# A change to a kernel

A Trainium2 kernel in raw Bass. Each change is traced through the code before it is run; then its result is given, and at the end why.

## The inputs

From the reference program:

~~~python
kernel_name = 'mk_sandwich_d1_jaxref_r4_343e3b'
_drawn_inputs = setup_inputs
def setup_inputs(seed: int=0):
    np.random.seed(seed)
    _w = jnp.asarray
    def _L0_attn_setup():
        import jax, jax.numpy as jnp
        import numpy as np
        H = 16
        G = 4
        THETA = 10000.0
        def _rope(x, cos, sin):
            x0 = x[..., ::2]
            x1 = x[..., 1::2]
            r0 = x0 * cos - x1 * sin
            r1 = x0 * sin + x1 * cos
            return jnp.stack([r0, r1], axis=-1).reshape(x.shape)
        key = jax.random.key(seed)
        ks = jax.random.split(key, 5)
        B, S, D = (2, 512, 256)
        return {'x': jax.random.normal(ks[0], (B, S, D), jnp.float32), 'Wq': jax.random.normal(ks[1], (D, D), jnp.float32) * 0.02, 'Wk': jax.random.normal(ks[2], (D, D // G), jnp.float32) * 0.02, 'Wv': jax.random.normal(ks[3], (D, D // G), jnp.float32) * 0.02, 'Wo': jax.random.normal(ks[4], (D, D), jnp.float32) * 0.02}
    _L0_attn_in = _L0_attn_setup()
    def _L0_ffn_setup():
        import jax, jax.numpy as jnp
        import numpy as np
        THRESH_FACTOR = 0.7
        def ternary_quantize(w):
            delta = THRESH_FACTOR * jnp.mean(jnp.abs(w))
            return jnp.where(w > delta, 1.0, jnp.where(w < -delta, -1.0, 0.0)).astype(w.dtype)
        key = jax.random.key(seed)
        k1, k2, k3 = jax.random.split(key, 3)
        B, S, D_IN, D_OUT = (8, 1024, 256, 256)
        inp = {'input': jax.random.normal(k1, (B, S, D_IN), dtype=jnp.float32), 'weight': jax.random.normal(k2, (D_OUT, D_IN), dtype=jnp.float32) * (1.0 / np.sqrt(D_IN)), 'alpha': jnp.ones((1,), dtype=jnp.float32), 'bias': jax.random.normal(k3, (D_OUT,), dtype=jnp.float32) * (1.0 / np.sqrt(D_IN))}
        return inp
    _L0_ffn_in = _L0_ffn_setup()
    _d = {'L0_attn_x': _L0_attn_in['x'], 'L0_attn_Wq': _L0_attn_in['Wq'], 'L0_attn_Wk': _L0_attn_in['Wk'], 'L0_attn_Wv': _L0_attn_in['Wv'], 'L0_attn_Wo': _L0_attn_in['Wo'], 'L0_ffn_weight': _L0_ffn_in['weight'], 'L0_ffn_alpha': _L0_ffn_in['alpha'], 'L0_ffn_bias': _L0_ffn_in['bias']}
    _x0 = _d['L0_attn_x']
    _d['L0_attn_x'] = jax.random.normal(jax.random.fold_in(jax.random.key(seed), 1), (8, 1024, 256), dtype=_x0.dtype)
    del _x0
    return _d
def setup_inputs(seed=0):
    import zlib
    import numpy as np
    out = dict(_drawn_inputs(seed))
    spreads = {}
    factors = {'L0_attn_Wq': 3.738, 'L0_attn_Wk': 3.697, 'L0_ffn_bias': 8.0}
    for name, (base, spread) in spreads.items():
        noise = np.random.default_rng([zlib.crc32(name.encode()), seed]).standard_normal(out[name].shape)
        drawn = base * np.exp(spread * noise) if base else spread * noise
        out[name] = jnp.asarray(drawn.astype(out[name].dtype))
    for name, factor in factors.items():
        out[name] = (out[name] * factor).astype(out[name].dtype)
    return out
~~~

## The kernel

This version passes the check below. Parts that the changes do not touch are left out, as marked.

~~~python
import concourse.bass as bass
from concourse import mybir
from contextlib import ExitStack
F32 = mybir.dt.float32
BF16 = mybir.dt.bfloat16
ALU = mybir.AluOpType
ACT = mybir.ActivationFunctionType
AX = mybir.AxisListType
P = 128
B, S, D = 8, 1024, 256
H, HKV = 16, 4
G = H // HKV
HD = D // H
NPAIR = HD // 2
HALF = S // 2
KT = S // P
ST = HALF // P
DT = D // P
EPS = 1e-5
THETA = 10000.0
SCALE = float(D) ** -0.5
THRESH = 0.7
QPARTS = (0, 0, 1, 1, 0, 2)
KPARTS = (0, 1, 0, 1, 2, 0)
NBLK = len(QPARTS)
KROWS = NBLK * HD
MROWS = 2
RING = 3
PSLOTS = 4
LAG = 2
STEPS = HKV * KT
LEAD = 12
TURN = (-LEAD) % KT + 1
LAST = B - 1
NGROUP = 2 * HKV
VCOLS = 32
PRO = {11: [("XT", 0, 0), ("XT", 1, 0)], 12: [("XT", 0, 1), ("XT", 1, 1)],
       13: [("K", 0)], 14: [("K", 1)], 17: [("Q", 0, 0)], 18: [("Q", 0, 1)], 19: [("V",)]}
PRO1 = {5: [("Q", 1, 0)], 6: [("Q", 1, 1)]}
PRO1_LEAD = {4 - LEAD: [("Q", 1, 0)], 5 - LEAD: [("Q", 1, 1)]}
EPI = {3: [("OT", 3)], 7: [("ONT", 0), ("ONT", 1)], 8: [("WO", 0)], 9: [("WO", 1)],
       21: [("HT", 0), ("HT", 1)], 22: [("FF", 0)], 23: [("FF", 1)]}
OWN = {12: [("OT", 0)], 20: [("OT", 1)], 28: [("OT", 2)]}
X_MOM, A_MOM = (0, 1, 2, 5, 6, 7, 8, 8), (9, 10, 12, 13)
Y_MOM, F_MOM = (16, 17, 18, 18), (26, 27, 28, 29)
DIVIDE = {4: 3, 15: 0, 23: 1, 31: 2}
X_NORM, A_NORM, Y_NORM, BIAS, F_NORM = 9, 14, 19, 24, 30
K_ROT, Q_ROT, Q1_ROT = 16, 20, 7
K_SPLIT, Q_SPLIT, Q1_SPLIT = (17, 19, 21, 22), (5, 6, 6, 8, 8, 9), (20, 21, 22, 22, 23, 24)
Q_ROT0, Q_SPLIT0 = 23, (24, 25, 26, 27, 28, 29)
K_STAGE = 23
Q_LOAD = 10
ROT_OPS = (3, 6, 6)
ROT_ALL = sum(ROT_OPS)
SPLIT_OPS = (4, 6, 6)
SPLIT_ALL = sum(SPLIT_OPS)
class Half:
    def __init__(self, b, qc, scores=True, maxima=STEPS, turned=range(1, HKV + 1), pro=None, pro1=None,
                 epi=None, base=0, first=0, steps=STEPS, load_x=None, flush=True):
        self.b, self.qc = b, qc
        self.scores = scores
        self.maxima = maxima
        self.turned = turned
        self.pro = pro
        self.pro1 = pro1
        self.epi = epi
        self.base = base
# ... lines 68 to 70 left out
        self.flush = flush
        self.alone = not scores and not maxima
        self.very_first = scores and not flush
        self.group0 = b * NGROUP + qc * HKV
        self.place = {}
        n = 0
        for s in self.steps:
            if scores:
# ... lines 79 to 85 left out
    def turns(self, s):
        return s % KT == TURN and s // KT + 1 in self.turned
    def jobs(self, s):
        out = [("MT", s // KT)] if self.turns(s) else []
        if self.pro is not None:
            out += PRO.get(s, [])
        if self.pro1 is not None:
            out += (PRO1 if self.scores else PRO1_LEAD).get(s, [])
        if self.epi is not None:
            out += EPI.get(s, [])
        if self.scores:
            out += OWN.get(s, [])
        return out
    def done(self, *job):
        return self.base + self.place[job] + 1
def sandwich_kernel(nc, x, wq, wk, wv, wo, wf, alpha, bias, rope_q, rope_k, out):
    ctx = ExitStack()
    with ctx:
        def sb(name, shape, dt):
            return ctx.enter_context(nc.sbuf_tensor(name, shape, dt))
        def sem(name):
            return ctx.enter_context(nc.semaphore(name))
# ... lines 108 to 113 left out
        v_next = sb("v_next", [P, KT, HKV * HD], F32)
        v_cols = sb("v_cols", [P, HKV, KT, VCOLS], F32)
# ... lines 116 to 123 left out
        cs_q = sb("cs_q", [P, 2, S], F32)
        cs_k = sb("cs_k", [P, 2, HALF], F32)
        heads = sb("heads", [P, 2, HALF], F32)
        turned = sb("turned", [P, 2, ST, P], F32)
        inv_sum = sb("inv_sum", [P, 2, ST, G], F32)
        attn = sb("attn", [P, ST, D], F32)
        actT = sb("actT", [P, DT, HALF], F32)
        act = sb("act", [P, ST, D], F32)
        res = sb("res", [P, ST, D], F32)
# ... lines 133 to 137 left out
        wo_sb = sb("wo_sb", [P, DT, D], F32)
# ... lines 139 to 141 left out
        wfT = sb("wfT", [P, DT, D], F32)
# ... lines 143 to 147 left out
        ident = sb("ident", [P, P], F32)
        ident_h = sb("ident_h", [P, P], BF16)
        m_half = sb("m_half", [P, KT], F32)
        def stats(name, n):
            return (sb(f"{name}_bn", [P, n, 6], F32), sb(f"{name}_mv", [P, n, 2], F32),
                    sb(f"{name}_nm", [P, n], F32), sb(f"{name}_ve", [P, n], F32),
                    sb(f"{name}_rs", [P, n], F32))
        st_x, st_a, st_y, st_f = stats("sx", KT), stats("sa", ST), stats("sy", ST), stats("sf", ST)
        ring = ctx.enter_context(nc.psum_tensor("ring", [P, RING, 512], F32))
        smax = ctx.enter_context(nc.psum_tensor("smax", [P, 2, 2, 512], F32))
        pv = ctx.enter_context(nc.psum_tensor("pv", [P, 512], F32))
        passed = sem("passed")
        proj_loaded = sem("proj_loaded")
        late_loaded = sem("late_loaded")
        consts = sem("consts")
# ... lines 163 to 167 left out
        ring_full = sem("ring_full")
        ring_read = sem("ring_read")
# ... lines 170 to 172 left out
        max_loaded = sem("max_loaded")
        pv_step = sem("pv_step")
        heads_read = sem("heads_read")
        v_ready = sem("v_ready")
        x_mom = sem("x_mom")
        a_mom = sem("a_mom")
        y_mom = sem("y_mom")
# ... lines 180 to 187 left out
        q_loaded = [sem("q_loaded0"), sem("q_loaded1")]
        k_staged = sem("k_staged")
        k_loaded = [sem(f"k_loaded{g}") for g in range(HKV)]
        normed = sem("normed")
        stored = sem("stored")
        def schedule(half, eng, prepare=None):
            h = Half(0, 0, scores=False, maxima=0, turned=(), pro=0, flush=False)
            half(h)
            at = h.count
            if prepare:
                prepare(at)
            h = Half(0, 0, scores=False, turned=(0,), base=at, first=-LEAD, steps=0,
                     load_x=1, pro1=0, flush=False)
            half(h)
            at += h.count
            h = Half(0, 0, pro=1, base=at, flush=False)
            half(h)
            at += h.count
            n1 = Half(0, 1, pro1=0, epi=(0, 0)).count
            n0 = Half(0, 0, pro=0, epi=(0, 0)).count
            with eng.Fori(0, B - 2) as b:
                base = b * (n1 + n0) + at
                half(Half(b, 1, pro1=b + 1, epi=(b, 0), base=base, load_x=b + 2))
                half(Half(b + 1, 0, pro=b + 2, epi=(b, 1), base=base + n1))
            at += (B - 2) * (n1 + n0)
            h = Half(B - 2, 1, pro1=LAST, epi=(B - 2, 0), base=at)
            half(h)
            at += h.count
            h = Half(LAST, 0, epi=(B - 2, 1), base=at)
            half(h)
            at += h.count
            h = Half(LAST, 1, epi=(LAST, 0), maxima=STEPS - LEAD, turned=range(1, HKV), base=at)
            half(h)
            at += h.count
            h = Half(B, 0, scores=False, maxima=0, turned=(), epi=(B - 1, 1), base=at)
            half(h)
        def at_least(eng, s, value):
            if not isinstance(value, int) or value > 0:
                eng.wait_ge(s, value)
        def root(eng, st, n, mom, norm, nth):
            _, _, _, ve, rs = st
            eng.wait_ge(mom, (nth + 1) * (2 * n + 2))
            eng.tensor_tensor(rs[:, :], ve[:, :], m_half[:, 0:n], ALU.pow).then_inc(norm, 1)
        def normalise(eng, dst, src, st, n, norm, nth, per):
            _, _, nm, _, rs = st
            eng.wait_ge(norm, RAISED + nth * per + 1)
            eng.sem_inc(passed, 1)
            for t in range(n):
                eng.tensor_scalar(dst[:, t, :], src[:, t, :], nm[:, t:t + 1], rs[:, t:t + 1],
                                  ALU.add, ALU.mult).then_inc(norm, 1)
        def rotate_k(eng, h):
            own, other = rot_in[:, 0, 0, :], rot_in[:, 0, 1, :]
            eng.wait_ge(ring_read, h.done("K", 1))
            at_least(eng, rot_step, h.pro * ROT_ALL)
            eng.tensor_tensor(rot_mul[:, 0, :], own, cs_k[:, 0, :], ALU.mult).then_inc(rot_step, 1)
            eng.tensor_tensor(rot_mul[:, 1, :], other, cs_k[:, 1, :], ALU.mult).then_inc(rot_step, 1)
            eng.wait_ge(rot_step, h.pro * ROT_ALL + 2)
            at_least(eng, parts_step, h.pro * SPLIT_ALL)
            eng.tensor_tensor(rot_out[:, 0, :], rot_mul[:, 0, :], rot_mul[:, 1, :],
                              ALU.add).then_inc(rot_step, 1)
        def rotate_q(eng, h, row, a):
# ... lines 249 to 254 left out
            eng.tensor_tensor(rot_mul[:, 1, :], odd, cs[:, 1, :], ALU.mult).then_inc(rot_step, 1)
            eng.tensor_tensor(rot_mul[:, 2, :], even, cs[:, 1, :], ALU.mult).then_inc(rot_step, 1)
            eng.tensor_tensor(rot_mul[:, 3, :], odd, cs[:, 0, :], ALU.mult).then_inc(rot_step, 1)
            eng.wait_ge(rot_step, before + 4)
            eng.wait_ge(parts_step, row * SPLIT_ALL + sum(SPLIT_OPS[:a + 1]))
# ... lines 260 to 263 left out
        def norm_attention(eng, nth):
            normalise(eng, act, act, st_a, ST, a_norm, nth, ST + 2)
            eng.wait_ge(a_norm, RAISED + nth * (ST + 2) + ST + 1)
            eng.wait_ge(res_loaded, (nth + 1) * 16)
            eng.tensor_tensor(res[:, :, :], res[:, :, :], act[:, :, :], ALU.add).then_inc(a_norm, 1)
        def add_bias(eng, h):
            eng.wait_ge(ring_read, h.done("FF", 1))
            for t in range(ST):
                eng.tensor_tensor(act[:, t, :], act[:, t, :], bias_sb[:, :], ALU.add).then_inc(biased, 1)
        def norm_forward(eng, nth):
            normalise(eng, act, act, st_f, ST, f_norm, nth, ST + 2)
            eng.wait_ge(f_norm, RAISED + nth * (ST + 2) + ST + 1)
            eng.tensor_tensor(res[:, :, :], res[:, :, :], act[:, :, :], ALU.add).then_inc(f_norm, 1)
        def roots(eng, h, s):
            if h.pro is not None and s == X_NORM:
                root(eng, st_x, KT, x_mom, x_norm, h.pro)
            if h.epi is not None:
                nth = h.epi[0] * 2 + h.epi[1]
                for at, st, mom, norm in ((A_NORM, st_a, a_mom, a_norm), (Y_NORM, st_y, y_mom, y_norm),
                                          (F_NORM, st_f, f_mom, f_norm)):
                    if s == at:
                        root(eng, st, ST, mom, norm, nth)
        def between(eng, h, s):
            if h.pro is not None:
                if s == X_NORM:
                    normalise(eng, x_in, x_in, st_x, KT, x_norm, h.pro, KT + 1)
                if s == K_ROT:
                    rotate_k(eng, h)
                if s == (Q_ROT0 if h.alone else Q_ROT):
                    rotate_q(eng, h, h.pro, 0)
            if h.pro1 is not None and s == (Q1_ROT if h.scores else 6 - LEAD):
                rotate_q(eng, h, h.pro1, 1)
            if h.epi is not None:
                nth = h.epi[0] * 2 + h.epi[1]
                if s == A_NORM:
                    norm_attention(eng, nth)
                if s == Y_NORM:
                    normalise(eng, act, res, st_y, ST, y_norm, nth, ST + 1)
                if s == BIAS:
                    add_bias(eng, h)
                if s == F_NORM:
                    norm_forward(eng, nth)
        block = ctx.enter_context(nc.Block())
        @block.sync
        def _(eng):
# ... lines 309 to 318 left out
            def load_q(b, qc):
                before = b * SPLIT_ALL + sum(SPLIT_OPS[:1 + qc])
                for part, ready in ((0, 1), (1, 4), (2, 6)):
                    eng.wait_ge(parts_step, before + ready)
                    for blk, eo in [(m, eo) for m in range(NBLK) if QPARTS[m] == part for eo in range(2)]:
                        r = blk * HD + eo * NPAIR
                        eng.dma_start(q_rows[r:r + NPAIR, qc, :, :],
                                      q_parts[:, part, eo, qc, :]).then_inc(q_loaded[qc], 16)
            def stage_k(b):
                for g in range(HKV):
                    at_least(eng, k_loaded[g], b * 16)
                eng.sem_inc(passed, 1)
                place_k(b, k_next)
            def place_k(b, dst):
                for part, ready in ((0, 1), (1, 3), (2, 4)):
                    eng.wait_ge(parts_step, b * SPLIT_ALL + ready)
                    for blk, a in [(m, a) for m in range(NBLK) if KPARTS[m] == part for a in range(2)]:
                        eng.dma_start(dst[blk * HD:(blk + 1) * HD, :, a * HALF:(a + 1) * HALF],
                                      k_parts[a * P // 2:(a + 1) * P // 2, part, :]).then_inc(k_staged, 16)
            def take_k(b, g):
                eng.wait_ge(k_staged, (b + 1) * 16 * 2 * NBLK)
                eng.dma_start(k_rows[0:KROWS, g, :], k_next[:, g, :]).then_inc(k_loaded[g], 16)
            def load_res(b, qc):
                eng.wait_ge(stored, RAISED + (b * 2 + qc) * 16)
                eng.dma_start(res[:, :, :], x[bass.ds(b, 1), qc * HALF:(qc + 1) * HALF, :]
                              .rearrange("a (t p) d -> p (a t) d", p=P)).then_inc(res_loaded, 16)
            def half(h):
                if h.load_x is not None:
                    eng.wait_ge(ring_full, h.base)
                    eng.sem_inc(passed, 1)
                    eng.dma_start(x_in[:, :, :], x[bass.ds(h.load_x, 1), :, :]
                                  .rearrange("a (t p) d -> p (a t) d", p=P)).then_inc(x_loaded, 16)
                if h.epi is not None:
                    load_res(*h.epi)
                if h.scores or h.flush:
                    eng.wait_ge(ring_full, h.base)
                    eng.sem_inc(passed, 1)
                if h.scores and h.qc == 0 and h.flush:
                    load_q(h.b, 1)
                    take_k(h.b, HKV - 1)
                for s in h.steps:
                    if s == Q_LOAD and h.scores and h.pro1 is not None:
                        load_q(h.pro1, 0)
                    if s == Q_LOAD and h.very_first:
                        load_q(0, 1)
                    if h.turns(s):
                        nxt = h.qc * HKV + s // KT + 1
                        qc, g = nxt // HKV % 2, nxt % HKV
                        eng.wait_ge(ring_read, h.done("MT", s // KT))
                        eng.dma_start(q_rows[KROWS:KROWS + MROWS, qc, g * G:(g + 1) * G, :],
                                      max_rows[:, nxt % 2, :]).then_inc(max_loaded, 16)
                    if h.scores and h.qc == 1 and s % KT == 0 and s > 0 and h.b is not LAST:
                        eng.wait_ge(ring_full, h.done("ST", s - 1, G - 1))
                        take_k(h.b + 1, s // KT - 1)
                    if h.pro is not None and s == K_STAGE:
                        if h.alone:
                            place_k(0, k_rows)
                        else:
                            stage_k(h.pro)
                    if h.epi is not None and s == STEPS - 1:
                        eb, eq = h.epi
                        eng.wait_ge(f_norm, RAISED + (eb * 2 + eq + 1) * (ST + 2))
                        eng.dma_start(out[bass.ds(eb, 1), eq * HALF:(eq + 1) * HALF, :]
                                      .rearrange("a (t p) d -> p (a t) d", p=P), res[:, :, :])\
                           .then_inc(stored, 16)
                if h.alone and h.pro is not None:
                    load_q(0, 0)
                    eng.wait_ge(k_staged, 16 * 2 * NBLK)
                    for g in range(HKV):
                        eng.sem_inc(k_loaded[g], 16)
# ... lines 389 to 391 left out
        def _(eng):
            for s in (x_norm, a_norm, y_norm, f_norm):
                eng.sem_inc(s, RAISED)
            eng.memset(ident[:, :], 0.0).then_inc(consts, 1)
            eng.memset(ident_h[:, :], 0.0).then_inc(consts, 1)
            eng.wait_ge(consts, 2)
            for m in (ident, ident_h):
                eng.affine_select(out=m[:, :], in_=m[:, :], compare_op=ALU.not_equal, fill=1.0, base=0,
                                  pattern=[[-1, P]], channel_multiplier=1).then_inc(consts, 1)
            eng.memset(ones[:, :], 1.0).then_inc(consts, 1)
            eng.memset(m_half[:, :], -0.5).then_inc(consts, 1)
            eng.wait_ge(consts, 6)
            eng.memset(k_rows[KROWS:KROWS + MROWS, :, :], -1.0).then_inc(consts, 1)
            eng.wait_ge(consts, 7)
            eng.memset(v_cols[:, :, :, :], 0.0).then_inc(consts, 1)
            eng.wait_ge(consts, 8)
            eng.memset(v_cols[:, :, :, HD:HD + 1], 1.0).then_inc(consts, 1)
            eng.wait_ge(consts, CONSTS)
            def take_v(h, b, g):
                eng.sem_inc(passed, 1)
                eng.tensor_copy(v_cols[:, g, :, 0:HD], v_next[:, :, g * HD:(g + 1) * HD])\
                   .then_inc(v_ready, 1)
            def half(h):
                for s in h.steps:
                    if h.scores and h.flush and h.qc == 0 and s == 3:
                        eng.wait_ge(pv_step, h.group0 * KT)
                        take_v(h, h.b, HKV - 1)
                    if h.scores and h.qc == 1 and s % KT == 3 and s > KT and h.b is not LAST:
                        g = s // KT - 1
                        eng.wait_ge(pv_step, (h.group0 + g + 1) * KT)
                        take_v(h, h.b + 1, g)
                    if h.alone and h.pro is not None and s == K_ROT:
                        eng.wait_ge(ring_read, h.done("V"))
                        for g in range(HKV):
                            take_v(h, 0, g)
                    roots(eng, h, s)
                    if not h.alone:
                        between(eng, h, s)
            def prepare(at):
                eng.wait_ge(proj_loaded, 5 * 16)
                eng.wait_ge(late_loaded, 4 * 16)
            schedule(half, eng, prepare)
        @block.scalar
        def _(eng):
            def prepare(at):
                eng.wait_ge(late_loaded, 4 * 16)
                eng.activation(wf_neg[:, :, :], wf_in[:, :, :], ACT.Abs, accum_out=abs_sum[:, :])\
                   .then_inc(abs_done, 1)
                eng.wait_ge(w_prep, WP_TURNED)
                eng.activation(wfT[:, 0, :], ring[:, 0, 0:D], ACT.Copy).then_inc(abs_done, 1)
                eng.activation(wfT[:, 1, :], ring[:, 0, D:2 * D], ACT.Copy).then_inc(abs_done, 1)
            def move(dst, src):
                eng.activation(dst, src, ACT.Copy).then_inc(ring_read, 1)
            def half(h):
                n = 0
                for s in h.steps:
                    if s % KT == LAG and ((s > LAG and h.scores) or (s == LAG and h.flush)):
                        read_heads(h, s // KT - 1)
                    if h.scores:
                        step = h.group0 * KT + s
                        at_least(eng, pv_step, step - PSLOTS + 1)
                        for j in range(G):
                            eng.wait_ge(ring_full, h.done("ST", s, j))
                            eng.activation(probs[:, s % PSLOTS, j, :], ring[:, n % RING, :], ACT.Exp,
                                           scale=SCALE).then_inc(ring_read, 1)
                            n += 1
                    for job in h.jobs(s):
                        kind, a = job[0], job[1:]
                        src = ring[:, n % RING, :]
                        eng.wait_ge(ring_full, h.done(*job))
                        if kind == "MT":
                            par = (a[0] + 1) % 2
                            at_least(eng, max_loaded, (h.group0 + a[0]) * 16)
                            move(max_rows[:, par, :], src[0:MROWS * G * ST, 0:P // 2].bitcast(BF16))
                        elif kind == "XT":
                            move(xT[:, a[0], a[1] * HALF:(a[1] + 1) * HALF], src)
                        elif kind == "K":
                            at_least(eng, rot_step, (h.pro - 1) * ROT_ALL + 2)
                            move(rot_in[:, 0, a[0], :], src)
                        elif kind == "Q":
                            row = h.pro1 if a[0] else h.pro
                            at_least(eng, rot_step, row * ROT_ALL + (7 if a[0] else -2))
                            move(rot_in[:, 1, a[1], :], src)
                        elif kind == "V":
                            at_least(eng, v_ready, h.pro * HKV)
                            move(v_next[:, :, :].rearrange("p t n -> p (t n)"), src)
                        elif kind == "OT":
                            nth = h.group0 + (a[0] if a[0] < 3 else -1)
                            at_least(eng, normed, (nth - 1) * 2)
                            move(turned[:, a[0] % 2, :, :].rearrange("p t n -> p (t n)"), src)
                        elif kind in ("ONT", "HT"):
                            move(actT[:, a[0], :], src)
                        elif kind == "WO":
                            eng.wait_ge(f_norm, RAISED + (h.epi[0] * 2 + h.epi[1]) * (ST + 2))
                            move(act[:, 2 * a[0]:2 * a[0] + 2, :].rearrange("p t n -> p (t n)"), src)
                        elif kind == "FF":
                            move(act[:, 2 * a[0]:2 * a[0] + 2, :].rearrange("p t n -> p (t n)"), src)
                        n += 1
            def read_heads(h, g):
                nth = h.group0 + g
                eng.wait_ge(pv_step, (nth + 1) * KT)
                eng.activation(heads[:, g % 2, :], pv[:, :], ACT.Copy).then_inc(heads_read, 1)
            schedule(half, eng, prepare)
        @block.tensor
        def _(eng):
            eng.wait_ge(consts, CONSTS)
            def prepare(at):
                eng.wait_ge(ring_read, at)
                eng.wait_ge(abs_done, 1)
                eng.matmul(ring[:, 1, 0:1], ones[:, :], abs_sum[:, :], start=True, stop=True)\
                   .then_inc(w_prep, 1)
                eng.wait_ge(w_prep, WP_TURNED - 1)
                for dt in range(DT):
                    for ot in range(DT):
                        mm = eng.transpose(ring[:, 0, dt * D + ot * P:dt * D + (ot + 1) * P],
                                           wf_tern[:, ot, dt * P:(dt + 1) * P], ident[:, :])
                mm.then_inc(w_prep, 1)
                eng.wait_ge(abs_done, 3)
            def maxima(h, g, unit):
# ... lines 511 to 539 left out
            def half(h):
                n = 0
                for s in h.steps:
# ... lines 543 to 558 left out
                    for job in h.jobs(s):
# ... lines 560 to 575 left out
                        elif kind == "K":
                            if h.alone and a[0] == 0:
                                eng.wait_ge(proj_loaded, 5 * 16)
                                eng.wait_ge(w_cols, 4 * DT)
                            eng.wait_ge(ring_read, h.done("XT", 1, 1))
                            for dt in range(DT):
                                for half_of, eo in ((0, 0), (0, 1), (1, 0), (1, 1)):
# ... lines 583 to 596 left out
                                    mm = eng.matmul(dst[:, t * HKV * HD:(t + 1) * HKV * HD],
                                                    xT[:, dt, t * P:(t + 1) * P], wv_sb[:, dt, :],
                                                    start=(dt == 0), stop=(dt == DT - 1))
                        elif kind == "OT":
                            nth = h.group0 + (a[0] if a[0] < 3 else -1)
                            eng.wait_ge(heads_read, nth + 1)
                            for t in range(ST):
                                mm = eng.transpose(dst[:, t * P:(t + 1) * P],
                                                   heads[:, a[0] % 2, t * P:(t + 1) * P], ident[:, :])
                        elif kind == "ONT":
                            eng.wait_ge(normed, h.group0 * 2)
                            for t in range(ST):
                                mm = eng.transpose(dst[:, t * P:(t + 1) * P],
                                                   attn[:, t, a[0] * P:(a[0] + 1) * P], ident[:, :])
                        elif kind == "HT":
                            eng.wait_ge(y_norm, RAISED + (h.epi[0] * 2 + h.epi[1] + 1) * (ST + 1))
                            for t in range(ST):
                                mm = eng.transpose(dst[:, t * P:(t + 1) * P],
                                                   act[:, t, a[0] * P:(a[0] + 1) * P], ident[:, :])
                        elif kind in ("WO", "FF"):
                            w = wo_sb if kind == "WO" else wfT
                            eng.wait_ge(ring_read, h.done("ONT" if kind == "WO" else "HT", 1))
                            for t in range(2):
                                for dt in range(DT):
                                    mm = eng.matmul(dst[:, t * D:(t + 1) * D],
                                                    actT[:, dt, (2 * a[0] + t) * P:(2 * a[0] + t + 1) * P],
                                                    w[:, dt, :], start=(dt == 0), stop=(dt == DT - 1))
                        mm.then_inc(ring_full, 1)
                        n += 1
            schedule(half, eng, prepare)
        @block.vector
        def _(eng):
            def part_columns():
                eng.wait_ge(proj_loaded, 5 * 16)
                for dt in range(DT):
                    for eo in range(2):
                        eng.tensor_copy(wq_sb[:, dt, eo, :, :],
                                        wq_in[:, dt, :].rearrange("p (h i e) -> p e i h", h=H, e=2)[:, eo])\
                           .then_inc(w_cols, 1)
                        eng.tensor_copy(wk_sb[:, dt, eo, :, :],
                                        wk_in[:, dt, :].rearrange("p (h i e) -> p e i h", h=HKV, e=2)[:, eo])\
                           .then_inc(w_cols, 1)
            eng.wait_ge(consts, CONSTS)
            def prepare(at):
                eng.wait_ge(late_loaded, 4 * 16)
# ... lines 642 to 657 left out
            def moments(src, st, n, mom, nth, t, tiles):
                bn, mv, nm, ve, _ = st
                at = nth * (2 * n + 2)
                for i in range(t, t + tiles):
                    eng.bn_stats(bn[:, i, :], src[:, i, :]).then_inc(mom, 1)
                if t + tiles == n:
                    eng.wait_ge(mom, at + n)
                    eng.sem_inc(passed, 1)
                    for i in range(n):
                        eng.bn_aggr(mv[:, i, :], bn[:, i, :]).then_inc(mom, 1)
                    eng.wait_ge(mom, at + 2 * n)
                    eng.tensor_scalar(nm[:, :], mv[:, :, 0], -1.0, None, ALU.mult).then_inc(mom, 1)
                    eng.tensor_scalar(ve[:, :], mv[:, :, 1], EPS, None, ALU.add).then_inc(mom, 1)
# ... lines 671 to 684 left out
            def split_q(row, a, i):
                src, dst = rot_out[:, :, :], [q_parts[:, m, :, a, :] for m in range(3)]
                before = row * SPLIT_ALL + sum(SPLIT_OPS[:a + 1])
                if i == 0:
                    eng.wait_ge(rot_step, row * ROT_ALL + sum(ROT_OPS[:a + 2]))
                    at_least(eng, q_loaded[a], row * 16 * 2 * NBLK)
                    eng.tensor_copy(dst[0], src).then_inc(parts_step, 1)
                elif i == 3:
                    eng.wait_ge(parts_step, before + 3)
                    eng.tensor_copy(dst[1], src).then_inc(parts_step, 1)
                else:
                    eo = (i - 1) % 3
# ... lines 697 to 700 left out
            def pieces(s, when):
                return [i for i, at in enumerate(when) if at == s]
            def due(s, when):
                return (when.index(s), when.count(s)) if s in when else None
            def divide(h, g):
                nth = h.group0 + (g if g < 3 else -1)
                eng.wait_ge(ring_read, h.done("OT", g))
                if g == 0 and h.epi is not None:
                    eng.wait_ge(ring_full, h.done("ONT", 1))
                src = turned[:, g % 2, :, :].rearrange("p t (j c) -> p t j c", c=VCOLS)
                inv = inv_sum[:, g % 2, :, :]
                at_least(eng, normed, (nth - 1) * 2)
                eng.reciprocal(inv, src[:, :, :, HD]).then_inc(normed, 1)
                eng.wait_ge(normed, nth * 2 + 1)
                eng.tensor_tensor(attn[:, :, g * G * HD:(g + 1) * G * HD].rearrange("p t (j c) -> p t j c", c=HD),
                                  src[:, :, :, 0:HD], inv.unsqueeze(3).broadcast_to([P, ST, G, HD]),
                                  ALU.mult).then_inc(normed, 1)
            def reduce_max(h, g, unit):
                eng.wait_ge(max_full, (h.group0 + g) * G * ST + unit + 1)
                eng.tensor_reduce(row_max[:, g % 2, unit:unit + 1],
                                  smax[:, unit % 2, :, :].rearrange("p c n -> p (c n)"),
                                  AX.X, ALU.max).then_inc(max_read, 1)
            def split_max(h, g):
                nth, par = h.group0 + g, g % 2
                eng.wait_ge(max_read, (nth + 1) * G * ST)
                if h.scores:
                    eng.wait_ge(ring_full, h.done("MT", g - 3) if g >= 3 else h.base)
                m1, m2 = max_parts[:, par, 0, :], max_parts[:, par, 1, :]
                eng.tensor_copy(m1, row_max[:, par, :]).then_inc(max_split, 1)
                eng.wait_ge(max_split, nth * 2 + 1)
                eng.tensor_tensor(m2, row_max[:, par, :], m1, ALU.subtract).then_inc(max_split, 1)
            def half(h):
                if h.epi is not None:
                    nth_epi = h.epi[0] * 2 + h.epi[1]
                for s in h.steps:
                    g, part = (s + LEAD) // KT, (s + LEAD) % KT
                    if s < h.maxima:
                        if part == 0:
                            at_least(eng, max_split, (h.group0 + g - 1) * 2)
                        reduce_max(h, g, 2 * part)
                        reduce_max(h, g, 2 * part + 1)
                        if part == KT - 1:
                            split_max(h, g)
                    if h.pro is not None:
                        if now := due(s, X_MOM):
                            if now[0] == 0:
                                eng.wait_ge(x_loaded, (h.pro + 1) * 16)
                                eng.wait_ge(x_norm, RAISED + h.pro * (KT + 1))
                            moments(x_in, st_x, KT, x_mom, h.pro, *now)
                        if h.alone:
                            between(eng, h, s)
                            if s == X_NORM:
                                part_columns()
                        if s in K_SPLIT:
                            split_k(h.pro, K_SPLIT.index(s))
                        if h.alone and s in Q_SPLIT0:
                            split_q(h.pro, 0, Q_SPLIT0.index(s))
                    if h.pro1 is not None:
                        if h.scores and s in Q_SPLIT:
                            for i in pieces(s, Q_SPLIT):
                                split_q(h.pro1, 0, i)
                        if h.scores and s in Q1_SPLIT:
                            for i in pieces(s, Q1_SPLIT):
                                split_q(h.pro1, 1, i)
                    if h.very_first and s in Q_SPLIT:
                        for i in pieces(s, Q_SPLIT):
                            split_q(0, 1, i)
                    if h.epi is not None:
                        if h.alone:
                            between(eng, h, s)
                        if DIVIDE.get(s) == HKV - 1:
                            divide(h, HKV - 1)
                        if now := due(s, A_MOM):
                            if now[0] == 0:
                                eng.wait_ge(a_norm, RAISED + nth_epi * (ST + 2))
                            eng.wait_ge(ring_read, h.done("WO", now[0] // 2))
                            moments(act, st_a, ST, a_mom, nth_epi, *now)
                        if now := due(s, Y_MOM):
                            if now[0] == 0:
                                eng.wait_ge(a_norm, RAISED + (nth_epi + 1) * (ST + 2))
                                eng.wait_ge(y_norm, RAISED + nth_epi * (ST + 1))
                            moments(res, st_y, ST, y_mom, nth_epi, *now)
                        if now := due(s, F_MOM):
                            if now[0] == 0:
                                eng.wait_ge(biased, (nth_epi + 1) * ST)
                                eng.wait_ge(f_norm, RAISED + nth_epi * (ST + 2))
                            moments(act, st_f, ST, f_mom, nth_epi, *now)
                    if h.scores and DIVIDE.get(s, HKV) < HKV - 1:
                        divide(h, DIVIDE[s])
            schedule(half, eng, prepare)
RAISED = 1
CONSTS = 9
WP_TURNED = 8
def rope_tables():
    import numpy as np
    inv = 1.0 / THETA ** (np.arange(0, D, 2, dtype=np.float32) / np.float32(D))
    ang = np.arange(S, dtype=np.float32)[None, :] * inv.astype(np.float32)[:, None]
    cs = np.stack([np.cos(ang), np.sin(ang)]).astype(np.float32)
    q = cs.reshape(2, H, NPAIR, S).transpose(0, 2, 1, 3).reshape(2, P, S)
    c, sn = (cs[i, :NPAIR].reshape(NPAIR, 2, HALF).transpose(1, 0, 2) for i in range(2))
    k = np.zeros((2, 2, NPAIR, HKV, 2, HALF), np.float32)
    k[:, :, :, :, 0] = c[:, None, :, None]
    k[:, 0, :, :, 1] = -sn[:, :, None]
    k[:, 1, :, :, 1] = sn[:, :, None]
    return np.ascontiguousarray(q), k.reshape(P, 2, HALF)
_INS = ["L0_attn_x", "L0_attn_Wq", "L0_attn_Wk", "L0_attn_Wv", "L0_attn_Wo", "L0_ffn_weight",
        "L0_ffn_alpha", "L0_ffn_bias"]
def kernel(**inputs):
    import numpy as np
    import concourse.bacc as bacc
    from concourse.bass_utils import run_bass_kernel_spmd as run
    nc = bacc.Bacc("TRN2", target_bir_lowering=False, num_devices=1)
    arrays = {f"in_{n}": np.ascontiguousarray(inputs[n]) for n in _INS}
    arrays["rope_q"], arrays["rope_k"] = rope_tables()
    args = [nc.dram_tensor(n, a.shape, F32, kind="ExternalInput").ap() for n, a in arrays.items()]
    out = nc.dram_tensor("out_0", (B, S, D), F32, kind="ExternalOutput").ap()
    sandwich_kernel(nc, *args, out)
    r = run(nc, [arrays], core_ids=[0])
    return r.results[0]["out_0"]
~~~

## The check

Each version is built for the chip and then run in the instruction-level simulator with its race detector on. The run must end, and the outputs must be finite and agree with the reference within bounds. A version can fail by a data race, a semaphore race, a deadlock, NaN or inf, wrong values, a read of memory that it has not written, or a refusal by the build. The simulator fills memory that was never written with NaN and refuses most reads of bytes that still belong to an earlier tile. The race detector takes semaphore waits and drains, with what follows from them, as order. Queue order serves between TensorE's matmuls and transposes, except in the row-tile case below; on another engine it does not order a compute instruction's write after an earlier compute instruction's read, whatever the distance. It also counts as data races, when nothing orders them, two engines on one PSUM bank and 32-partition quadrant, reads included; two matmuls from different row tiles of one tiling mode into one bank and quadrant; and two Pool instructions in which different Q7 cores both read or both write the same 16 partitions, the cores being counted from each operand's start partition. A wait on an engine's compute instruction covers its earlier compute instructions. Most reads of SBUF or PSUM bytes last written under another tensor's name are refused, padding included.

## Change 1, to the kernel above

~~~diff
--- before.py
+++ after.py
@@ -33,17 +33,17 @@
 TURN = (-LEAD) % KT + 1
 LAST = B - 1
 NGROUP = 2 * HKV
-VCOLS = 32
+FOLD = 2 * G * HALF // P
+VCOLS = 2 * HD
 PRO = {11: [("XT", 0, 0), ("XT", 1, 0)], 12: [("XT", 0, 1), ("XT", 1, 1)],
        13: [("K", 0)], 14: [("K", 1)], 17: [("Q", 0, 0)], 18: [("Q", 0, 1)], 19: [("V",)]}
 PRO1 = {5: [("Q", 1, 0)], 6: [("Q", 1, 1)]}
 PRO1_LEAD = {4 - LEAD: [("Q", 1, 0)], 5 - LEAD: [("Q", 1, 1)]}
-EPI = {3: [("OT", 3)], 7: [("ONT", 0), ("ONT", 1)], 8: [("WO", 0)], 9: [("WO", 1)],
+EPI = {8: [("WO", 0)], 9: [("WO", 1)],
        21: [("HT", 0), ("HT", 1)], 22: [("FF", 0)], 23: [("FF", 1)]}
-OWN = {12: [("OT", 0)], 20: [("OT", 1)], 28: [("OT", 2)]}
 X_MOM, A_MOM = (0, 1, 2, 5, 6, 7, 8, 8), (9, 10, 12, 13)
 Y_MOM, F_MOM = (16, 17, 18, 18), (26, 27, 28, 29)
-DIVIDE = {4: 3, 15: 0, 23: 1, 31: 2}
+INVERT, SCALED = {20: 0, 4: -1}, {25: 0, 7: -1}
 X_NORM, A_NORM, Y_NORM, BIAS, F_NORM = 9, 14, 19, 24, 30
 K_ROT, Q_ROT, Q1_ROT = 16, 20, 7
 K_SPLIT, Q_SPLIT, Q1_SPLIT = (17, 19, 21, 22), (5, 6, 6, 8, 8, 9), (20, 21, 22, 22, 23, 24)
@@ -72,6 +72,7 @@
         self.alone = not scores and not maxima
         self.very_first = scores and not flush
         self.group0 = b * NGROUP + qc * HKV
+        self.pair0 = b * (NGROUP // 2) + qc * (HKV // 2)
         self.place = {}
         n = 0
         for s in self.steps:
@@ -93,8 +94,6 @@
             out += (PRO1 if self.scores else PRO1_LEAD).get(s, [])
         if self.epi is not None:
             out += EPI.get(s, [])
-        if self.scores:
-            out += OWN.get(s, [])
         return out
     def done(self, *job):
         return self.base + self.place[job] + 1
@@ -124,9 +123,12 @@
         cs_q = sb("cs_q", [P, 2, S], F32)
         cs_k = sb("cs_k", [P, 2, HALF], F32)
         heads = sb("heads", [P, 2, HALF], F32)
-        turned = sb("turned", [P, 2, ST, P], F32)
-        inv_sum = sb("inv_sum", [P, 2, ST, G], F32)
-        attn = sb("attn", [P, ST, D], F32)
+        pairs = sb("pairs", [P, DT, HALF], F32)
+        sums = sb("sums", [P, DT, FOLD], F32)
+        inv_sums = sb("inv_sums", [P, DT, FOLD], F32)
+        inv_rows = sb("inv_rows", [P, DT, HALF], F32)
+        inv_dram = nc.dram_tensor("inv_sums_dram", (DT, 2 * G, HALF), F32, kind="Internal").ap()
+        attnT = sb("attnT", [P, DT, HALF], F32)
         actT = sb("actT", [P, DT, HALF], F32)
         act = sb("act", [P, ST, D], F32)
         res = sb("res", [P, ST, D], F32)
@@ -173,6 +175,10 @@
         max_loaded = sem("max_loaded")
         pv_step = sem("pv_step")
         heads_read = sem("heads_read")
+        heads_moved = sem("heads_moved")
+        inverted = sem("inverted")
+        inv_stored = sem("inv_stored")
+        inv_spread = sem("inv_spread")
         v_ready = sem("v_ready")
         x_mom = sem("x_mom")
         a_mom = sem("a_mom")
@@ -188,7 +194,7 @@
         q_loaded = [sem("q_loaded0"), sem("q_loaded1")]
         k_staged = sem("k_staged")
         k_loaded = [sem(f"k_loaded{g}") for g in range(HKV)]
-        normed = sem("normed")
+        divided = sem("divided")
         stored = sem("stored")
         def schedule(half, eng, prepare=None):
             h = Half(0, 0, scores=False, maxima=0, turned=(), pro=0, flush=False)
@@ -274,6 +280,15 @@
             normalise(eng, act, act, st_f, ST, f_norm, nth, ST + 2)
             eng.wait_ge(f_norm, RAISED + nth * (ST + 2) + ST + 1)
             eng.tensor_tensor(res[:, :, :], res[:, :, :], act[:, :, :], ALU.add).then_inc(f_norm, 1)
+        def scale_heads(eng, h, pair):
+            eng.wait_ge(inv_spread, (h.pair0 + pair + 1) * 16)
+            if pair < 0:
+                eng.wait_ge(ring_full, h.base)
+            elif h.epi is not None:
+                eng.wait_ge(ring_full, h.done("WO", 1))
+            eng.sem_inc(passed, 1)
+            eng.tensor_tensor(attnT[:, pair % DT, :], pairs[:, pair % DT, :], inv_rows[:, pair % DT, :], ALU.mult)\
+               .then_inc(divided, 1)
         def roots(eng, h, s):
             if h.pro is not None and s == X_NORM:
                 root(eng, st_x, KT, x_mom, x_norm, h.pro)
@@ -284,6 +299,8 @@
                     if s == at:
                         root(eng, st, ST, mom, norm, nth)
         def between(eng, h, s):
+            if s in SCALED and (h.scores if SCALED[s] >= 0 else h.flush):
+                scale_heads(eng, h, SCALED[s])
             if h.pro is not None:
                 if s == X_NORM:
                     normalise(eng, x_in, x_in, st_x, KT, x_norm, h.pro, KT + 1)
@@ -342,6 +359,27 @@
                 eng.wait_ge(stored, RAISED + (b * 2 + qc) * 16)
                 eng.dma_start(res[:, :, :], x[bass.ds(b, 1), qc * HALF:(qc + 1) * HALF, :]
                               .rearrange("a (t p) d -> p (a t) d", p=P)).then_inc(res_loaded, 16)
+            def move_heads(h, g):
+                eng.wait_ge(heads_read, h.group0 + g + 1)
+                eng.sem_inc(passed, 1)
+                if g % 2 == 0:
+                    at_least(eng, divided, h.pair0 + g // 2 - 1)
+                    eng.sem_inc(passed, 1)
+                r = g % 2 * (P // 2)
+                eng.dma_start(pairs[r:r + P // 2, g // 2 % 2, :], heads[0:P:2, g % 2, :])\
+                   .then_inc(heads_moved, 16)
+                eng.dma_start(sums[r:r + P // 2, g // 2 % 2, :], heads[1:P:VCOLS, g % 2, :])\
+                   .then_inc(heads_moved, 16)
+            def spread_inverses(h, pair):
+                eng.wait_ge(inverted, h.pair0 + pair + 1)
+                eng.sem_inc(passed, 1)
+                eng.dma_start(inv_dram[pair % DT, :, :].rearrange("j (k n) -> (j k) n", n=FOLD),
+                              inv_sums[:, pair % DT, :]).then_inc(inv_stored, 16)
+                eng.wait_ge(inv_stored, (h.pair0 + pair + 1) * 16)
+                eng.sem_inc(passed, 1)
+                eng.dma_start(inv_rows[:, pair % DT, :],
+                              inv_dram[pair % DT, :, :].unsqueeze(1).broadcast_to([2 * G, HD, HALF]))\
+                   .then_inc(inv_spread, 16)
             def half(h):
                 if h.load_x is not None:
                     eng.wait_ge(ring_full, h.base)
@@ -354,13 +392,16 @@
                     eng.wait_ge(ring_full, h.base)
                     eng.sem_inc(passed, 1)
                 if h.scores and h.qc == 0 and h.flush:
-                    load_q(h.b, 1)
                     take_k(h.b, HKV - 1)
                 for s in h.steps:
+                    if s % KT == LAG and ((s > LAG and h.scores) or (s == LAG and h.flush)):
+                        move_heads(h, s // KT - 1)
+                    if s in INVERT and (h.scores if INVERT[s] >= 0 else h.flush):
+                        spread_inverses(h, INVERT[s])
                     if s == Q_LOAD and h.scores and h.pro1 is not None:
                         load_q(h.pro1, 0)
-                    if s == Q_LOAD and h.very_first:
-                        load_q(0, 1)
+                    if s == Q_LOAD and h.scores and h.qc == 0:
+                        load_q(h.b, 1)
                     if h.turns(s):
                         nxt = h.qc * HKV + s // KT + 1
                         qc, g = nxt // HKV % 2, nxt % HKV
@@ -403,13 +444,11 @@
             eng.wait_ge(consts, 6)
             eng.memset(k_rows[KROWS:KROWS + MROWS, :, :], -1.0).then_inc(consts, 1)
             eng.wait_ge(consts, 7)
-            eng.memset(v_cols[:, :, :, :], 0.0).then_inc(consts, 1)
-            eng.wait_ge(consts, 8)
-            eng.memset(v_cols[:, :, :, HD:HD + 1], 1.0).then_inc(consts, 1)
+            eng.memset(v_cols[:, :, :, :], 1.0).then_inc(consts, 1)
             eng.wait_ge(consts, CONSTS)
             def take_v(h, b, g):
                 eng.sem_inc(passed, 1)
-                eng.tensor_copy(v_cols[:, g, :, 0:HD], v_next[:, :, g * HD:(g + 1) * HD])\
+                eng.tensor_copy(v_cols[:, g, :, :].rearrange("p k (c v) -> p k c v", v=2)[:, :, :, 0], v_next[:, :, g * HD:(g + 1) * HD])\
                    .then_inc(v_ready, 1)
             def half(h):
                 for s in h.steps:
@@ -475,11 +514,7 @@
                         elif kind == "V":
                             at_least(eng, v_ready, h.pro * HKV)
                             move(v_next[:, :, :].rearrange("p t n -> p (t n)"), src)
-                        elif kind == "OT":
-                            nth = h.group0 + (a[0] if a[0] < 3 else -1)
-                            at_least(eng, normed, (nth - 1) * 2)
-                            move(turned[:, a[0] % 2, :, :].rearrange("p t n -> p (t n)"), src)
-                        elif kind in ("ONT", "HT"):
+                        elif kind == "HT":
                             move(actT[:, a[0], :], src)
                         elif kind == "WO":
                             eng.wait_ge(f_norm, RAISED + (h.epi[0] * 2 + h.epi[1]) * (ST + 2))
@@ -490,6 +525,7 @@
             def read_heads(h, g):
                 nth = h.group0 + g
                 eng.wait_ge(pv_step, (nth + 1) * KT)
+                at_least(eng, heads_moved, (nth - 1) * 32)
                 eng.activation(heads[:, g % 2, :], pv[:, :], ACT.Copy).then_inc(heads_read, 1)
             schedule(half, eng, prepare)
         @block.tensor
@@ -597,29 +633,21 @@
                                     mm = eng.matmul(dst[:, t * HKV * HD:(t + 1) * HKV * HD],
                                                     xT[:, dt, t * P:(t + 1) * P], wv_sb[:, dt, :],
                                                     start=(dt == 0), stop=(dt == DT - 1))
-                        elif kind == "OT":
-                            nth = h.group0 + (a[0] if a[0] < 3 else -1)
-                            eng.wait_ge(heads_read, nth + 1)
-                            for t in range(ST):
-                                mm = eng.transpose(dst[:, t * P:(t + 1) * P],
-                                                   heads[:, a[0] % 2, t * P:(t + 1) * P], ident[:, :])
-                        elif kind == "ONT":
-                            eng.wait_ge(normed, h.group0 * 2)
-                            for t in range(ST):
-                                mm = eng.transpose(dst[:, t * P:(t + 1) * P],
-                                                   attn[:, t, a[0] * P:(a[0] + 1) * P], ident[:, :])
                         elif kind == "HT":
                             eng.wait_ge(y_norm, RAISED + (h.epi[0] * 2 + h.epi[1] + 1) * (ST + 1))
                             for t in range(ST):
                                 mm = eng.transpose(dst[:, t * P:(t + 1) * P],
                                                    act[:, t, a[0] * P:(a[0] + 1) * P], ident[:, :])
                         elif kind in ("WO", "FF"):
-                            w = wo_sb if kind == "WO" else wfT
-                            eng.wait_ge(ring_read, h.done("ONT" if kind == "WO" else "HT", 1))
+                            src, w = (attnT, wo_sb) if kind == "WO" else (actT, wfT)
+                            if kind == "WO":
+                                eng.wait_ge(divided, (h.epi[0] * 2 + h.epi[1] + 1) * 2)
+                            else:
+                                eng.wait_ge(ring_read, h.done("HT", 1))
                             for t in range(2):
                                 for dt in range(DT):
                                     mm = eng.matmul(dst[:, t * D:(t + 1) * D],
-                                                    actT[:, dt, (2 * a[0] + t) * P:(2 * a[0] + t + 1) * P],
+                                                    src[:, dt, (2 * a[0] + t) * P:(2 * a[0] + t + 1) * P],
                                                     w[:, dt, :], start=(dt == 0), stop=(dt == DT - 1))
                         mm.then_inc(ring_full, 1)
                         n += 1
@@ -702,24 +730,14 @@
                 return [i for i, at in enumerate(when) if at == s]
             def due(s, when):
                 return (when.index(s), when.count(s)) if s in when else None
-            def divide(h, g):
-                nth = h.group0 + (g if g < 3 else -1)
-                eng.wait_ge(ring_read, h.done("OT", g))
-                if g == 0 and h.epi is not None:
-                    eng.wait_ge(ring_full, h.done("ONT", 1))
-                src = turned[:, g % 2, :, :].rearrange("p t (j c) -> p t j c", c=VCOLS)
-                inv = inv_sum[:, g % 2, :, :]
-                at_least(eng, normed, (nth - 1) * 2)
-                eng.reciprocal(inv, src[:, :, :, HD]).then_inc(normed, 1)
-                eng.wait_ge(normed, nth * 2 + 1)
-                eng.tensor_tensor(attn[:, :, g * G * HD:(g + 1) * G * HD].rearrange("p t (j c) -> p t j c", c=HD),
-                                  src[:, :, :, 0:HD], inv.unsqueeze(3).broadcast_to([P, ST, G, HD]),
-                                  ALU.mult).then_inc(normed, 1)
             def reduce_max(h, g, unit):
                 eng.wait_ge(max_full, (h.group0 + g) * G * ST + unit + 1)
                 eng.tensor_reduce(row_max[:, g % 2, unit:unit + 1],
                                   smax[:, unit % 2, :, :].rearrange("p c n -> p (c n)"),
                                   AX.X, ALU.max).then_inc(max_read, 1)
+            def invert(h, pair):
+                eng.wait_ge(heads_moved, (h.pair0 + pair + 1) * 2 * 32)
+                eng.reciprocal(inv_sums[:, pair % DT, :], sums[:, pair % DT, :]).then_inc(inverted, 1)
             def split_max(h, g):
                 nth, par = h.group0 + g, g % 2
                 eng.wait_ge(max_read, (nth + 1) * G * ST)
@@ -741,6 +759,8 @@
                         reduce_max(h, g, 2 * part + 1)
                         if part == KT - 1:
                             split_max(h, g)
+                    if s in INVERT and (h.scores if INVERT[s] >= 0 else h.flush):
+                        invert(h, INVERT[s])
                     if h.pro is not None:
                         if now := due(s, X_MOM):
                             if now[0] == 0:
@@ -768,8 +788,6 @@
                     if h.epi is not None:
                         if h.alone:
                             between(eng, h, s)
-                        if DIVIDE.get(s) == HKV - 1:
-                            divide(h, HKV - 1)
                         if now := due(s, A_MOM):
                             if now[0] == 0:
                                 eng.wait_ge(a_norm, RAISED + nth_epi * (ST + 2))
@@ -785,11 +803,9 @@
                                 eng.wait_ge(biased, (nth_epi + 1) * ST)
                                 eng.wait_ge(f_norm, RAISED + nth_epi * (ST + 2))
                             moments(act, st_f, ST, f_mom, nth_epi, *now)
-                    if h.scores and DIVIDE.get(s, HKV) < HKV - 1:
-                        divide(h, DIVIDE[s])
             schedule(half, eng, prepare)
 RAISED = 1
-CONSTS = 9
+CONSTS = 8
 WP_TURNED = 8
 def rope_tables():
     import numpy as np
~~~

### Trace

1. The diff, hunk by hunk.
- Constants: `FOLD = 2 * G * HALF // P` = 32. `VCOLS = 2 * HD` is still 32. OT and ONT leave the ring, and `INVERT`/`SCALED` are new.
- `Half`: `pair0` is added and the OWN jobs are dropped.
- Buffers: turned, inv_sum and attn go. pairs, sums, inv_sums, inv_rows, attnT and DRAM inv_dram come in.
- Semaphores: heads_moved, inverted, inv_stored, inv_spread and divided are added; normed goes.
- `scale_heads` multiplies pairs by inv_rows in `between`.
- Sync gains `move_heads` and `spread_inverses`, and `load_q(h.b, 1)` moves to step 10.
- Pool: v_cols is filled with ones and V is written on even columns. CONSTS is 8.
- ACT and PE: the OT/ONT jobs go, heads gets a new wait, and WO reads attnT.
- Vector: `divide` is replaced by `invert`.

2. Layout. v_cols alternates V and 1, so for each of four j values pv has 16 even rows of head data and 16 odd rows equal to the sum. `heads[0:P:2]` gives 64 rows, j*16+c, placed at 0 or 64 of pairs. Channel (g//2)*128 + (g%2)*64 + j*16 + c equals head*16 + c, the order that wo_sb needs. `heads[1:P:VCOLS]` gives 4 rows of 512 = 2048 values, and sums takes 64 by 32 = 2048. In DRAM 8 by 512 folds to 128 rows of 32, and the broadcast `[2 * G, HD, HALF]` fills 128 rows in the same head order. Values agree.

3. Legality and first reads. The strided partitions of heads are in dim 0 of a DMA source, not of a compute operand. The new Pool multiply is SBUF only. Every new buffer is written whole before its first read: both halves of pairs and sums by two moves, inv_sums by `reciprocal`, inv_rows by the spread. CONSTS: 2 memsets, 2 selects, ones, m_half, k_rows, v_cols = 8. It agrees.

4. heads reuse. Is group nth-2 moved before ACT overwrites its slot? `at_least(eng, heads_moved, (nth - 1) * 32)` asks for groups 0..nth-2. Group nth-1's DMAs use the same semaphore and may already be issued: group 0 at s=10, group 1 at s=18, wait of 32 by ACT at s=26. But Vector waits for 64 in `invert` at s=20, and sync passes `eng.wait_ge(inverted, ...)` at s=20 before the max_rows DMA of s=21, which feeds q_rows for group 3's scores. Vector's reduces after s=20 also feed PE's maxima. The PE waits for these are left out. In half (LAST, 1), where maxima stop at s=20, the turn at s=21 still gives the chain. At odd pair boundaries, sync's wait on inverted precedes the next move. This appears ordered.

5. Other reuse by pair n.
- pairs: move of an even g waits `divided` n-1, so pairs 0..n-2 are scaled; that also covers inv_rows and the inv_dram read.
- sums: reciprocal n-2 is behind sync's inverted wait.
- inv_sums: store n-2 is behind sync's inv_stored wait, before pair n's moves.
- attnT: slot 1 waits `ring_full` at h.base, past the previous half's WO; slot 0 waits for WO 1 of its half.
- PE waits `divided` (nth+1)*2, with two per half.

6. The moved `load_q(h.b, 1)`. Sync still passes ring_full h.base first, so the q_rows readers of the previous half are done. The slot is needed only in the next half. No cycle is seen.

7. inv_spread: can a wait be met by two spreads' increments? Spread n adds 16, and Pool waits (n+1)*16. Sync itself never waits on inv_spread, so Pool must have passed its wait before sync issues spread n+1.
- Odd pair, spread at s=4, Pool wait at s=7, next spread at s=20: PE's WO at s=8 waits on divided. ACT's later heads_read follows PE, and sync's move at s=18 waits on heads_read. Ordered.
- Even pair, spread at s=20, Pool wait at s=25, next spread at s=4 of the next half: sync at s=31 waits `f_norm`, which Pool raises at s=30, after its s=25 wait. Ordered, but only under `if h.epi is not None and s == STEPS - 1`.

8. The first scored half is `Half(0, 0, pro=1, base=at, flush=False)`, with epi None. Spread 0 goes out at s=20, and Pool waits inv_spread >= 16 at s=25. Pool's only increment after that, up to step 4 of half (0, 1), is divided (besides passed). Readers of divided: the move of g=2 at s=26 asks `h.pair0 + g // 2 - 1` = 0, no wait. The move of g=-1 at s=2 of the next half is odd and asks nothing. PE's WO is at s=8 and the move of g=0 at s=10. Both come after s=4.

9. Is there another path to sync's s=4? Sync's waits in between are parts_step (Pool's rotations at s=16, before 25), k_loaded, ring_full, stored, heads_read and inverted 2. Vector reaches inverted 2 through heads_moved, reduces and K splits fed by s=16; the rotation of s=20 is consumed only at s=5. ACT's V move waits v_ready from the prologue. The very-first query load depends on earlier rotation work. Pool runs no take_v until s=19 of half (0, 1). `eng.Fori` is entered by each engine, with no barrier in the printed lines. No path.

10. Therefore spread 1 issues `.then_inc(inv_spread, 16)` without being ordered after Pool's wait for 16, and nothing makes sync wait for spread 0's own count on `inv_spread`. The inv_stored wait counts only the stores' increments. The Trainium skill's DMA page says two DMAs in flight on one semaphore can fill each other's count, since each engine posts its own increment, and that one queue does not order completions. The data slots differ, so the first complaint is about the semaphore.

11. Remaining places. In the last half Vector raises divided in Pool's place, but sync's f_norm wait before the last spread puts Pool's increments first. SBUF grows by about 4.5 KiB, and the total cannot be formed from the printed lines.

12. Weighing. Layout, counts and buffer reuse hold. The fault is the pair-0 wait on inv_spread in the one scored half without an epilogue: every schedule lacks the order, though real timing leaves many steps between them. A strict detector should report it as a semaphore race. The left-out lines could hide a link, which is the main doubt.

Verdict before the run: it fails with a semaphore race (chance of passing: 29 in 100).

### Result

The version failed with a semaphore race.

~~~text
SemaphoreRace: SP (I-219) increments semaphore 120:inv_spread from 16 to 32 and is not ordered after Pool (I-732)'s wait for it >= 16, which can be met by SP (I-138) (incremented it to 16) and also by this update: on hardware the wait may pass after either.
~~~

## Trying a fix

Steps 8 to 10 found it: SP's update of `inv_spread` from 16 to 32 is spread 1, and Pool's wait for 16 is pair 0's. A repair can order each spread behind the preceding one's full increment; `spread_inverses` covers every half.

~~~diff
--- before.py
+++ after.py
@@ -373,4 +373,5 @@
             def spread_inverses(h, pair):
                 eng.wait_ge(inverted, h.pair0 + pair + 1)
+                at_least(eng, inv_spread, (h.pair0 + pair) * 16)
                 eng.sem_inc(passed, 1)
                 eng.dma_start(inv_dram[pair % DT, :, :].rearrange("j (k n) -> (j k) n", n=FOLD),
~~~

Sync now issues spread n only after `inv_spread` reaches 16n, so its increment comes after those that Pool's wait for 16n counted. Pair 0 skips the wait. The awaited spread was issued earlier by sync and needs nothing later, so no cycle arises, and no space is added. The main risk is a second race that this one hid, most likely on `heads_moved`, whose order rests partly on left-out PE waits. Chance of passing: 80 in 100.

The patched version passed the check.

The patched version was not run on a chip. It cures the fault with real order: each spread's increment now follows the landing that the preceding wait counted. It orders a little more than the fault asks, since sync holds the store into `inv_dram` as well, although only the second DMA raises `inv_spread`. The wait could stand just before that DMA (not run). No race showed on `heads_moved`.

## Why change 1 failed

For a wait for at least a count, an increment that the wait did not count is safe when it is ordered after the wait, or after the increments that were counted. This is the rule that the detector applies, and the Trainium skill's DMA page gives its ground on hardware.

Before the change the inverse sums stayed on Vector: `reciprocal` wrote `inv_sum`, and a wait on `normed` came before its use, so no DMA was involved.

On a chip. By the DMA page `inv_rows` is likely not read before spread 0 has landed: store 1, a 128-partition DMA on all 16 engines, is issued after spread 0, each engine's increment lands after its earlier writes, and sync waits for store 1's full count before it issues spread 1. Many steps separate the two besides (not run).

The trace in hindsight. The verdict was right and by the true cause. Step 7 found the `f_norm` link under `h.epi is not None`, step 8 the half without it, and step 10 the pair of events, along with the second missing order, which the patched version supplies.

Step 9 is false in "no take_v until s=19": `s % KT == 3 and s > KT` first holds at s=11, still after s=4. Its list of sync's waits also omits the `ring_read` waits of the turns at s=21 and s=29, which, as the message shows, did not supply the order either. Step 6 is likely false in "needed only in the next half": Vector's `reduce_max` reaches g=4 at s=20 of the same half, so slot 1 is likely wanted then, after the load at step 10; the PE lines of `maxima` are left out.

Step 4 leaned on left-out PE waits. The pass shows that heads reuse, layout, values and space satisfy the check.

To carry over. When a DMA's completion semaphore is reused for successive transfers, check that each issue that a wait does not count is ordered after that wait or after the full increments that it counts, or, as in step 4, that the waiter is already ordered after its landing, and check separately the first pass, where a conditional wait that supplies that order may be skipped.
